# Two-layer GNN kernel: order of the grouped layer-norm work on ScalarE in the first block, and of the row-max transposes and reductions in the second

A Trainium2 kernel in raw Bass, reviewed for correctness before it was run.

## The reference

~~~python
import numpy as np
import jax
import jax.numpy as jnp
def _softmax(x, axis=-1):
    return jax.nn.softmax(x, axis=axis)
def _gelu(x):
    return jax.nn.gelu(x, approximate=True)
def _silu(x):
    return jax.nn.silu(x)
def _sigmoid(x):
    return jax.nn.sigmoid(x)
def _layernorm(x, axis=-1, eps=1e-5):
    m = jnp.mean(x, axis=axis, keepdims=True)
    v = jnp.var(x, axis=axis, keepdims=True)
    return (x - m) / jnp.sqrt(v + eps)
def _scatter_add(tgt, idx, src, axis=0):
    return tgt.at[idx].add(src)
def _segment_sum(src, seg, n):
    return jax.ops.segment_sum(src, seg, n)
kernel_name = 'mk_adj_preln_d2_adj_512_ac8174'
def setup_inputs(seed: int = 0):
    np.random.seed(seed)
    _w = jnp.asarray
    def _rec_inputs():
        import jax
        import jax.numpy as jnp
        _gk = jax.random.key(seed)
        x = -0.0002928 + 1 * jax.random.normal(jax.random.fold_in(_gk, 1), (3327, 512), jnp.float32)
        _a = jax.random.bernoulli(jax.random.fold_in(_gk, 2), 0.00961827, (3327, 3327))
        _a = jnp.logical_or(_a, jnp.eye(3327, dtype=bool))
        _af = _a.astype(jnp.float32)
        adj = _af
        return x, adj
    x, adj = _rec_inputs()
    def _L0_gnn_setup():
        import jax, jax.numpy as jnp
        import numpy as np
        N = 8192
        F_IN = 512
        F_OUT = 512
        DENSITY = 0.01
        key = jax.random.key(seed)
        k_x, k_adj, k_w, k_b = jax.random.split(key, 4)
        input_features = jax.random.normal(k_x, (N, F_IN), dtype=jnp.float32)
        adj = (jax.random.uniform(k_adj, (N, N)) < DENSITY).astype(jnp.float32)
        idx = jnp.arange(N)
        adj = adj.at[idx, idx].set(1.0)
        W = jax.random.normal(k_w, (F_IN, F_OUT), dtype=jnp.float32) / np.sqrt(F_IN)
        b = jax.random.normal(k_b, (F_OUT,), dtype=jnp.float32) * 0.01
        return {'input_features': input_features, 'adj': adj, 'W': W, 'b': b}
    _L0_gnn_all = _L0_gnn_setup()
    _L0_gnn_in = {k: v for k, v in _L0_gnn_all.items() if k in ('W', 'b', )}
    del _L0_gnn_all
    def _L1_gnn_setup():
        import jax, jax.numpy as jnp
        import numpy as np
        N_HEADS = 4
        N_HIDDEN = 512
        SLOPE = 0.01
        NEG = -1000000000.0
        key = jax.random.key(seed)
        k1, k2, k3, k4 = jax.random.split(key, 4)
        N, F_IN = (8192, 512)
        h = jax.random.normal(k1, (N, F_IN), dtype=jnp.float32)
        W = jax.random.normal(k2, (F_IN, N_HIDDEN * N_HEADS), dtype=jnp.float32) * 0.05
        a = jax.random.normal(k3, (N_HEADS, 2 * N_HIDDEN, 1), dtype=jnp.float32) * 0.05
        adj_mat = jnp.where(jax.random.uniform(k4, (N, N)) < 0.01, 0.0, NEG).astype(jnp.float32)
        return {'h': h, 'adj_mat': adj_mat, 'W': W, 'a': a}
    _L1_gnn_all = _L1_gnn_setup()
    _L1_gnn_in = {k: v for k, v in _L1_gnn_all.items() if k in ('W', 'a', )}
    del _L1_gnn_all
    return {
        "x": x,
        "adj": adj,
        "L0_gnn_W": _L0_gnn_in["W"],
        "L0_gnn_b": _L0_gnn_in["b"],
        "L1_gnn_W": _L1_gnn_in["W"],
        "L1_gnn_a": _L1_gnn_in["a"],
    }
def reference(x, adj, L0_gnn_W, L0_gnn_b, L1_gnn_W, L1_gnn_a):
    import jax
    import jax.numpy as jnp
    def _L0_gnn_ref(input_features, adj, W, b):
        import jax, jax.numpy as jnp
        import numpy as np
        N = 8192
        F_IN = 512
        F_OUT = 512
        DENSITY = 0.01
        A = (adj != 0).astype(input_features.dtype)
        hidden = input_features @ W + b
        deg = jnp.sum(A, axis=0)
        return A @ hidden / deg[:, None]
    def _L1_gnn_ref(h, adj_mat, W, a):
        import jax, jax.numpy as jnp
        import numpy as np
        N_HEADS = 4
        N_HIDDEN = 512
        SLOPE = 0.01
        NEG = -1000000000.0
        N = h.shape[0]
        ht = (h @ W).reshape(N, N_HEADS, N_HIDDEN).transpose(1, 0, 2)
        a_src = a[:, :N_HIDDEN, 0]
        a_dst = a[:, N_HIDDEN:, 0]
        src = jnp.einsum('hnd,hd->hn', ht, a_src)
        dst = jnp.einsum('hnd,hd->hn', ht, a_dst)
        e = jax.nn.leaky_relu(src[:, :, None] + dst[:, None, :], SLOPE) + adj_mat[None]
        att = jax.nn.softmax(e, axis=-1)
        h_prime = jnp.einsum('hij,hjd->hid', att, ht)
        return h_prime.mean(axis=0)
    h = jnp.maximum(_layernorm(x, axis=-1), 0.0)
    x = x + _L0_gnn_ref(h, adj, L0_gnn_W, L0_gnn_b)
    h = jnp.maximum(_layernorm(x, axis=-1), 0.0)
    x = x + _L1_gnn_ref(h, adj, L1_gnn_W, L1_gnn_a)
    return x
_drawn_inputs = setup_inputs
def setup_inputs(seed=0):
    import zlib
    import numpy as np
    out = dict(_drawn_inputs(seed))
    spreads = {}
    factors = {'L0_gnn_b': 6.089, 'L1_gnn_a': 5.031}
    for name, (base, spread) in spreads.items():
        noise = np.random.default_rng([zlib.crc32(name.encode()), seed]).standard_normal(out[name].shape)
        drawn = base * np.exp(spread * noise) if base else spread * noise
        out[name] = jnp.asarray(drawn.astype(out[name].dtype))
    for name, factor in factors.items():
        out[name] = (out[name] * factor).astype(out[name].dtype)
    return out
~~~

## The kernel before

This version deadlocked:

~~~text
DeadlockException: Deadlock detected!
simulate(): machine quiescent with 21 timeline(s) still parked — deadlock:
  core 0 I-15545: parked on SemWait { wait: SyncWait { sync_type: semaphore, id: 131, ant_name: Some("mx_done"), wait_mode: sem_ge_reg, wait_value: None, wait_reg: Some("SP_tmp_81") }, receive_overhead_ns: 0 }
  core 0 I-15685: parked on SemWait { wait: SyncWait { sync_type: semaphore, id: 133, ant_name: Some("a_ready"), wait_mode: sem_ge_reg, wait_value: None, wait_reg: Some("PE_tmp_2863") }, receive_overhead_ns: 12 }
  core 0 I-16554: parked on DeviceAcquire { device: Engine { engine: Pool, component: WAIT_STAGE }, role: OTHER, parts: DeviceParts { mask: 65535, mode: 0 } }
  core 0 I-2576: parked on SemWait { wait: SyncWait { sync_type: semaphore, id: 100, ant_name: Some("s_var"), wait_mode: sem_ge_imm, wait_value: Some(4), wait_reg: None }, receive_overhead_ns: 8 }
  core 0 I-2578: parked on DeviceAcquire { device: Engine { engine: Activation, component: WAIT_STAGE }, role: OTHER, parts: DeviceParts { mask: 65535, mode: 0 } }
  core 0 I-400: parked on SemWait { wait: SyncWait { sync_type: semaphore, id: 121, ant_name: Some("s_wmx"), wait_mode: sem_ge_imm, wait_value: Some(1), wait_reg: None }, receive_overhead_ns: 35 }
  core 0 I-402: parked on DeviceAcquire { device: Engine { engine: Pool, component: WAIT_STAGE }, role: OTHER, parts: DeviceParts { mask: 65535, mode: 0 } }
[cut]
~~~

Parts that the change does not touch are left out, as marked.

~~~python
from contextlib import ExitStack
import concourse.bass as bass
from concourse import mybir
F32 = mybir.dt.float32
F16 = mybir.dt.float16
ALU = mybir.AluOpType
ACT = mybir.ActivationFunctionType
AX_X = mybir.AxisListType.X
RMAX = bass.bass_isa.ReduceOp.max
N = 3327
P = 128
NT = (N + P - 1) // P
NP = NT * P
LASTP = N - (NT - 1) * P
D = 512
KT = D // P
H = 4
PAIRS = NT // 2
BW = 512
NB = (NP + BW - 1) // BW
FULL = NP // BW
LASTW = NP - FULL * BW
IT = BW // P
EPS = 1e-5
SLOPE = 0.01
HS = 2.0 ** 11
PS = 2.0 ** 15
ZS = 2.0 ** -27
WS = 2.0 ** 15
COEF = 1.0 / (ZS * HS * WS * H)
TINY = 1e-30
LOWEST = -3.0e38
ADJ_RING = 4
A_RING = 2
T_RING = 3
HL_RING = 3
# ... lines 37 to 48 left out
def gnn_kernel(nc, x, adjT, W0, b0, W1, a1, out):
    x1_dram = nc.dram_tensor("x1_dram", (NP, D), F32, kind="Internal").ap()
    rows_dram = nc.dram_tensor("rows_dram", (2 * H + 1, NP), F32, kind="Internal").ap()
# ... lines 52 to 54 left out
    with ExitStack() as ctx:
        def sb(name, size, dt):
            return ctx.enter_context(nc.sbuf_tensor(name, [P, size], dt))
        def sem(name):
            return ctx.enter_context(nc.semaphore(name))
# ... lines 60 to 134 left out
        vv4 = vv[:].rearrange("p (q h t) -> p q h t", q=2, h=H)
        rows3 = rows[:].rearrange("p (r t) -> p r t", t=NT)
        z_ps = ctx.enter_context(nc.psum_tensor("z_ps", [P, KT, 512], F32))
        o_ps = ctx.enter_context(nc.psum_tensor("o_ps", [P, 3, 512], F32))
        c_ps = ctx.enter_context(nc.psum_tensor("c_ps", [P, 512], F32))
# ... lines 140 to 154 left out
        def ln_scalars(dve, t0, t1, group):
# ... lines 156 to 163 left out
            nc.vector.scalar_tensor_tensor(out=nb[:, c], in0=mv3[:, c, 0], scalar=-1.0, in1=rs[:, c],
                                           op0=ALU.mult, op1=ALU.mult).then_inc(s_ln, 1)
        def ln_sqrt(act, t0, t1, group):
            act.wait_ge(s_var, group + 1)
            nc.scalar.activation(sd[:, t0:t1], ve[:, t0:t1], ACT.Sqrt).then_inc(s_sqrt, 1)
        groups0 = [(0, 4), (4, 10), (10, 18), (18, NT)]
        x_in = [sem(f"x_in{c}") for c in range(len(groups0))]
        w_in = [sem(f"w_in{k}") for k in range(KT)]
        a_in = sem("a_in")
# ... lines 173 to 199 left out
        with nc.Block() as block:
            @block.sync
            def _(sp):
                def load(b, p, slot, turn):
                    W = width(b)
# ... lines 205 to 212 left out
                def block_loads(b, first=0):
# ... lines 214 to 218 left out
                    load(b, PAIRS - 1, 0, PAIRS // ADJ_RING)
                for c, (t0, t1) in enumerate(groups0):
                    sp.dma_start(xs[:, t0:t1, :], x_t[:, t0:t1, :]).then_inc(x_in[c], 16)
                for slot in range(ADJ_RING):
# ... lines 223 to 259 left out
            def _(dve):
# ... lines 261 to 268 left out
                def pair(b, p, slot, turn):
                    W = width(b)
# ... lines 271 to 279 left out
                    for u in range(2):
                        dve.wait_ge(mx_done, g * 2 + MX0 + u)
                        nc.vector.tensor_tensor(adj_max[:, cols], adj_max[:, cols], adj_ring[:, slot, u, 0:W],
                                                ALU.max).then_inc(mx_done, 1)
                        dve.wait_ge(a_ready, g * 2 + u + 1)
                        dve.wait_ge(cnt_done, g * 2 + u + 1)
# ... lines 286 to 296 left out
                def evacuate(b):
                    W = width(b)
# ... lines 299 to 308 left out
                def stats(c):
                    t0, t1 = groups0[c]
                    dve.wait_ge(x_in[c], 16)
                    for t in range(t0, t1):
                        nc.vector.bn_stats(bst3[:, t], xs[:, t]).then_inc(s_bst, 1)
                    ln_stats(dve, t0, t1, s_bst, s_mv)
                    ln_scalars(dve, t0, t1, c)
                def first_block(c):
                    t0, t1 = groups0[c]
                    for p in range(t0 // 2, t1 // 2):
                        dve.wait_ge(h0_hi, p + 1)
                        nc.vector.tensor_tensor(h16[:, 1, 2 * p:2 * p + 2], xs[:, 2 * p:2 * p + 2],
                                                h16[:, 0, 2 * p:2 * p + 2], ALU.subtract).then_inc(h0_lo, 1)
                        if p == 0:
                            dve.wait_ge(s_const, 2)
                        pair(0, p, p % ADJ_RING, p // ADJ_RING)
                def w1_chunk(n):
                    k, h = n // H, n % H
                    if h == 0:
                        dve.wait_ge(w_in[k], 16)
                    nc.vector.tensor_reduce(wmx[:, n:n + 1], w_raw[:, k, h], AX_X, ALU.max,
                                            apply_absolute_value=True).then_inc(s_wred, 1)
                    for r in (2 * h, 2 * h + 1):
                        link(dve, nc.vector.tensor_tensor_reduce(
                            out=w_scaled, in0=w_raw[:, k, h], in1=a_bc[:, r], scale=1.0, scalar=0.0,
                            op0=ALU.mult, op1=ALU.add, accum_out=wa3[:, k, r:r + 1]))
                def w1_scale():
                    dve.wait_ge(s_wmax, 1)
                    link(dve, nc.vector.tensor_scalar(wmax[:], wmax[:], TINY, None, ALU.max))
                    link(dve, nc.vector.reciprocal(wsc[:], wmax[:]))
                    nc.vector.tensor_scalar(coef0[:], wmax[:], COEF, None, ALU.mult)
                    link(dve, nc.vector.tensor_scalar(invalid[:], valid[:, NT - 1:NT], -1.0, 1.0, ALU.mult,
                                                      ALU.add))
                    nc.vector.tensor_scalar(wsc[:], wsc[:], WS, None, ALU.mult).then_inc(s_wsc, 1)
                stats(0)
                stats(1)
                for c in range(len(groups0)):
                    first_block(c)
                    if c + 2 < len(groups0):
                        stats(c + 2)
                dve.wait_ge(b0_in, 16)
                for p in range(3):
                    pair(1, p, p, 0)
                evacuate(0)
                dve.wait_ge(a_in, 16)
                for p in range(3, PAIRS):
                    w1_chunk(p - 3)
                    pair(1, p, p % ADJ_RING, p // ADJ_RING)
                head(2)
                evacuate(1)
                for p in range(PAIRS - 3, KT * H):
                    w1_chunk(p)
                dve.wait_ge(s_wred, KT * H)
                nc.vector.tensor_reduce(wmx1[:], wmx, AX_X, ALU.max).then_inc(s_wmx, 1)
                for b in (2,):
                    rest(b)
                    head(b + 1)
                    w1_scale()
                    evacuate(b)
                with dve.Fori(3, FULL - 1) as b:
                    rest(b)
                    head(b + 1)
                    evacuate(b)
                for b in (FULL - 1, FULL):
                    rest(b)
                    if b < FULL:
                        head(b + 1)
                    evacuate(b)
            @block.scalar
            def _(act):
                def relu(c):
                    t0, t1 = groups0[c]
                    act.wait_ge(s_ln, c + 1)
                    for t in range(t0, t1):
                        nc.scalar.activation(xs[:, t], xs[:, t], ACT.Relu, bias=nb[:, t:t + 1],
                                             scale=rs[:, t:t + 1]).then_inc(h0_relu, 1)
                        if t % 2:
                            act.wait_ge(h0_relu, t + 1)
                            nc.scalar.activation(h16[:, 0, t - 1:t + 1], xs[:, t - 1:t + 1],
                                                 ACT.Copy).then_inc(h0_hi, 1)
                def degrees(b, p):
                    W = width(b)
                    Wv = W if W == BW else W - (NP - N)
                    g = b * PAIRS + p
                    for u in range(2):
                        act.wait_ge(a_ready, g * 2 + u + 1)
                        act.wait_ge(a_act, g * 2 + u + 2 * A_RING - 1)
                        nc.scalar.activation(junk[:, u, 0:Wv], a_ring[:, g % A_RING, u, 0:Wv], ACT.Copy,
                                             accum_out=degp3[:, bass.ds(p * 2 + u, 1), b]).then_inc(a_act, 1)
                def evacuate(b):
                    W = width(b)
                    act.wait_ge(o0_done, b * IT + 1)
                    for k in range(KT):
                        if k < KT - 1:
                            act.wait_ge(s0_bank, b * (KT - 1) + k + 1)
                        else:
                            act.wait_ge(a_pe, (b + 1) * PAIRS + A_RING)
                        nc.scalar.activation(s0t[:, k, 0:W], z_ps[:, k, 0:W], ACT.Copy,
                                             scale=1.0 / HS).then_inc(s0_out, 1)
                for c in range(2):
                    ln_sqrt(act, *groups0[c], c)
                    relu(c)
                for c, (t0, t1) in enumerate(groups0):
                    if c + 2 < len(groups0):
                        ln_sqrt(act, *groups0[c + 2], c + 2)
                    for p in range(t0 // 2, t1 // 2):
                        degrees(0, p)
                    if c + 2 < len(groups0):
                        relu(c + 2)
                evacuate(0)
                with act.Fori(1, FULL) as b:
                    with act.Fori(0, PAIRS) as p:
                        degrees(b, p)
                    evacuate(b)
                with act.Fori(0, PAIRS) as p:
                    degrees(FULL, p)
                evacuate(FULL)
            @block.tensor
            def _(pe):
                def pair(b, p, first=False, last=False, evacuated=None):
                    W = width(b)
                    g = b * PAIRS + p
                    if isinstance(b, int) and b == 0:
                        pe.wait_ge(h0_lo, p + 1)
                    pe.wait_ge(a_ready, g * 2 + 2)
                    for k in range(KT):
                        if evacuated is not None:
                            pe.wait_ge(s0_out, evacuated * KT + k + 1)
                        for u in range(2):
                            for s in range(2):
                                mm = nc.tensor.matmul(
                                    z_ps[:, k, 0:W], h16[:, s, p * 2 + u, k * P:(k + 1) * P],
                                    a_ring[:, g % A_RING, u, 0:W], start=first and u == 0 and s == 0,
                                    stop=last and u == 1 and s == 1)
                        if k == KT - 1:
                            mm.then_inc(a_pe, 1)
                        elif last:
                            mm.then_inc(s0_bank, 1)
                def project(b):
                    W = width(b)
                    n = W // P
                    pe.wait_ge(cnt_done, (b + 1) * NT + 1)
                    pe.wait_ge(cnt_sb, b + 1)
                    for it in range(n):
                        mm = nc.tensor.matmul(c_ps[:, it:it + 1], adj_cnt[:, bass.ds(b * BW + it * P, P)], ones16[:],
                                              start=True, stop=True)
                    mm.then_inc(cnt_ps, 1)
                    pe.wait_ge(s0_out, (b + 1) * KT)
                    for it in range(n):
                        f = b * IT + it
                        pe.wait_ge(o0_out, f + 1)
                        for k in range(KT):
                            mm = nc.tensor.matmul(o_ps[:, it % 2], s0t[:, k, it * P:(it + 1) * P], w0_sb[:, k],
                                                  start=k == 0, stop=k == KT - 1)
                        mm.then_inc(o0_done, 1)
                pe.wait_ge(w0_in, 16)
                pair(0, 0, first=True)
                def body(b):
                    with pe.Fori(1, PAIRS - 1) as p:
                        pair(b, p)
                    pair(b, PAIRS - 1, last=True)
                    pair(b + 1, 0, first=True, evacuated=b)
                    project(b)
                body(0)
                with pe.Fori(1, FULL - 1) as b:
                    body(b)
                for b in (FULL - 1, FULL):
                    with pe.Fori(1, PAIRS - 1) as p:
                        pair(b, p)
                    pair(b, PAIRS - 1, last=True)
                    if b < FULL:
                        pair(b + 1, 0, first=True, evacuated=b)
                    project(b)
        x_in1 = [sem(f"x_in1_{s}") for s in range(3)]
        x1_ready = sem("x1_ready")
        x1_bst = sem("x1_bst")
        s_mv1 = sem("s_mv1")
        x1_out = sem("x1_out")
        mt_ps = sem("mt_ps")
        mt_red = sem("mt_red")
        st1_ready = sem("st1_ready")
        st1_split = sem("st1_split")
        hi1_done = sem("hi1_done")
        tr_ps = sem("tr_ps")
        tr_sb = sem("tr_sb")
        sd_ps = sem("sd_ps")
        s_dmx = sem("s_dmx")
        s_dall = sem("s_dall")
        s_dn = sem("s_dn")
        s_vv = sem("s_vv")
        s_uarg = sem("s_uarg")
        s_uexp = sem("s_uexp")
        s_rows = sem("s_rows")
        rt_ps = sem("rt_ps")
        rt_sb = sem("rt_sb")
        rows_out = sem("rows_out")
        groups1 = [(0, 6), (6, 12), (12, 20), (20, NT)]
        NR = 2 * H + 1
        RH = NR * NT // 2
        max_groups = [(t, min(t + IT, NT)) for t in range(0, NT, IT)]
        row_stage = row_reg[:, 0:2 * P].rearrange("p (a i) -> p a i", a=2)
        with nc.Block() as block:
            @block.sync
            def _(sp):
                def load(p, slot, turn):
                    if not (isinstance(turn, int) and turn == 0):
                        sp.wait_ge(x1_ready, p * 2 - 4)
                    sp.dma_start(x_ring[:, slot], x_t[:, bass.ds(p * 2, 2), :]).then_inc(x_in1[slot], 16)
                def store(p):
                    sp.wait_ge(x1_ready, p * 2 + 2)
                    sp.dma_start(x1_t[:, bass.ds(p * 2, 2), :], xs[:, bass.ds(p * 2, 2)]).then_inc(x1_out, 16)
                for p in range(3):
                    load(p, p, 0)
                with sp.Fori(1, PAIRS // 3) as turn:
                    for slot in range(3):
                        load(turn * 3 + slot, slot, turn)
                        store(turn * 3 + slot - 3)
                load(PAIRS - 1, 0, PAIRS // 3)
                for p in range(PAIRS - 4, PAIRS):
                    store(p)
                sp.wait_ge(rt_sb, 2)
                rows_v = rows_dram.rearrange("r (t i) -> (r t) i", i=P)
                for a in range(2):
                    sp.dma_start(rows_v[a * RH:(a + 1) * RH, :], row_stage[0:RH, a]).then_inc(rows_out, 16)
                sp.wait_ge(rows_out, 32)
                sp.wait_ge(x1_out, 16 * PAIRS)
            @block.gpsimd
            def _(pool):
                pool.wait_ge(s_dmx, 1)
                nc.gpsimd.partition_all_reduce(dall[:], dmx[:], P, RMAX).then_inc(s_dall, 1)
            @block.scalar
            def _(act):
                def transposed(t):
                    act.wait_ge(tr_ps, t + 1)
                    if t >= 6:
                        act.wait_ge(sd_ps, t - 5)
                    nc.scalar.activation(ht_ring[:, t % 6], o_ps[:, t % 3]
                                         .rearrange("p (k i) -> p k i", k=KT), ACT.Copy).then_inc(tr_sb, 1)
                for c, (t0, t1) in enumerate(groups1):
                    ln_sqrt(act, t0, t1, len(groups0) + c)
                    act.wait_ge(s_ln, len(groups0) + c + 1)
                    for t in range(t0, t1):
                        p = t // 2
                        if t % 2 == 0 and p >= 4:
                            act.wait_ge(st1_split, p - 3)
                            act.wait_ge(tr_ps, 2 * (p - 3))
                        nc.scalar.activation(ln1_stage[:, p % 4, t % 2], xs[:, t], ACT.Relu, bias=nb[:, t:t + 1],
                                             scale=rs[:, t:t + 1]).then_inc(st1_ready, 1)
                        if t % 2:
                            act.wait_ge(st1_ready, t + 1)
                            nc.scalar.activation(h16[:, 0, t - 1:t + 1], ln1_stage[:, p % 4],
                                                 ACT.Copy).then_inc(hi1_done, 1)
                        if t > 0:
                            transposed(t - 1)
                transposed(NT - 1)
                for h in range(H):
                    act.wait_ge(s_dn, h + 1)
                    for q, f in ((0, 1.0), (1, SLOPE)):
                        nc.scalar.activation(vv4[:, q, h], dn3[:, h], ACT.Exp, scale=f).then_inc(s_vv, 1)
                act.wait_ge(s_uarg, 2 * H)
                nc.scalar.activation(rows[:, 0:2 * H * NT], rows[:, 0:2 * H * NT], ACT.Exp).then_inc(s_uexp, 1)
                for a in range(2):
                    act.wait_ge(rt_ps, a + 1)
                    nc.scalar.activation(row_stage[0:RH, a], o_ps[0:RH, a, 0:P], ACT.Copy).then_inc(rt_sb, 1)
            @block.tensor
            def _(pe):
                for n, (t0, t1) in enumerate(max_groups):
                    if n >= KT:
                        pe.wait_ge(mt_red, n - KT + 1)
                    for t in range(t0, t1):
                        mm = nc.tensor.transpose(z_ps[:, n % KT, (t - t0) * P:(t - t0 + 1) * P],
                                                 adj_max[:, t * P:(t + 1) * P], ident[:])
                    mm.then_inc(mt_ps, 1)
                def scores(t):
                    pe.wait_ge(tr_sb, t + 1)
                    for k in range(KT):
                        mm = nc.tensor.matmul(c_ps[:, t * 2 * H:(t + 1) * 2 * H], ht_ring[:, t % 6, k], wa3[:, k],
                                              start=k == 0, stop=k == KT - 1)
                    mm.then_inc(sd_ps, 1)
                for t in range(NT):
                    pe.wait_ge(st1_ready, t + 1)
                    if t >= 3:
                        pe.wait_ge(tr_sb, t - 2)
                    for k in range(KT):
                        mm = nc.tensor.transpose(o_ps[:, t % 3, k * P:(k + 1) * P],
                                                 ln1_stage[:, (t // 2) % 4, t % 2, k * P:(k + 1) * P], ident[:])
                    mm.then_inc(tr_ps, 1)
                    if t >= 1:
                        scores(t - 1)
                scores(NT - 1)
                pe.wait_ge(s_rows, 1)
                pe.wait_ge(tr_sb, NT)
                for a in range(2):
                    nc.tensor.transpose(o_ps[0:RH, a, 0:P], rows[:, a * RH:(a + 1) * RH],
                                        ident[:]).then_inc(rt_ps, 1)
            @block.vector
            def _(dve):
                link(dve, nc.vector.tensor_reduce(deg[:], degp3, AX_X, ALU.add))
                link(dve, nc.vector.tensor_tensor(deg[:, NT - 1:NT], deg[:, NT - 1:NT], invalid[:], ALU.add))
                link(dve, nc.vector.reciprocal(rdeg[:], deg[:]))
                def x1_pair(p, slot, turn):
                    dve.wait_ge(x_in1[slot], (turn + 1) * 16)
                    for u in range(2):
                        t = p * 2 + u
                        nc.vector.scalar_tensor_tensor(out=xs[:, t], in0=xs[:, t], scalar=rdeg[:, bass.ds(t, 1)],
                                                       in1=x_ring[:, slot, u], op0=ALU.mult,
                                                       op1=ALU.add).then_inc(x1_ready, 1)
                    for u in range(2):
                        t = p * 2 + u
                        dve.wait_ge(x1_ready, t + 1)
                        nc.vector.bn_stats(bst3[:, t], xs[:, t]).then_inc(x1_bst, 1)
                def split(c):
                    t0, t1 = groups1[c]
                    for p in range(t0 // 2, t1 // 2):
                        dve.wait_ge(hi1_done, p + 1)
                        nc.vector.tensor_tensor(h16[:, 1, 2 * p:2 * p + 2], ln1_stage[:, p % 4],
                                                h16[:, 0, 2 * p:2 * p + 2], ALU.subtract).then_inc(st1_split, 1)
                for c, (t0, t1) in enumerate(groups1):
                    for p in range(t0 // 2, t1 // 2):
                        x1_pair(p, p % 3, p // 3)
                    ln_stats(dve, t0, t1, x1_bst, s_mv1)
                    if c > 0:
                        split(c - 1)
                    ln_scalars(dve, t0, t1, len(groups0) + c)
                for n, (t0, t1) in enumerate(max_groups):
                    dve.wait_ge(mt_ps, n + 1)
                    nc.vector.tensor_reduce(rows3[:, 2 * H, t0:t1],
                                            z_ps[:, n % KT, 0:(t1 - t0) * P].rearrange("p (t i) -> p t i", i=P),
                                            AX_X, ALU.max).then_inc(mt_red, 1)
                split(len(groups1) - 1)
                dve.wait_ge(sd_ps, NT)
                link(dve, nc.vector.tensor_scalar(sdc, c_ps[:, 0:NT * 2 * H], 1.0 / HS, None, ALU.mult))
                nc.vector.tensor_reduce(dmx[:], sdc.rearrange("p (t r) -> p r t", r=2 * H), AX_X,
                                        ALU.max).then_inc(s_dmx, 1)
                dve.wait_ge(s_dall, 1)
                for h in range(H):
                    nc.vector.tensor_scalar(dn3[:, h], sdc3[:, :, 2 * h + 1], dall[:, 2 * h + 1:2 * h + 2], None,
                                            ALU.subtract).then_inc(s_dn, 1)
                for h in range(H):
                    link(dve, nc.vector.tensor_scalar(qq[:], sdc3[:, :, 2 * h], dall[:, 2 * h + 1:2 * h + 2], None,
                                                      ALU.add))
                    link(dve, nc.vector.scalar_tensor_tensor(out=lk[:], in0=qq[:], scalar=SLOPE, in1=qq[:],
                                                             op0=ALU.mult, op1=ALU.max))
                    nc.vector.tensor_tensor(rows3[:, 2 * h], qq[:], lk[:], ALU.subtract).then_inc(s_uarg, 1)
                    nc.vector.scalar_tensor_tensor(out=rows3[:, 2 * h + 1], in0=qq[:], scalar=SLOPE, in1=lk[:],
                                                   op0=ALU.mult, op1=ALU.subtract).then_inc(s_uarg, 1)
                    dve.wait_ge(s_uarg, 2 * h + 2)
                dve.wait_ge(s_vv, 2 * H)
                link(dve, nc.vector.tensor_scalar(vv[:].rearrange("p (r t) -> p r t", t=NT)[:, :, NT - 1],
                                                  vv[:].rearrange("p (r t) -> p r t", t=NT)[:, :, NT - 1],
                                                  valid[:, NT - 1:NT], None, ALU.mult))
                dve.wait_ge(s_uexp, 1)
                nc.vector.tensor_scalar(rows[:, 0:2 * H * NT], rows[:, 0:2 * H * NT], PS, None,
                                        ALU.mult).then_inc(s_rows, 1)
        u_in = [sem(f"u_in{h}") for h in range(H)]
        e_in = [sem(f"e_in{p}") for p in range(PAIRS)]
        mb_in = sem("mb_in")
        x1_in = sem("x1_in")
        out_st = sem("out_st")
        e_here = sem("e_here")
        e_sub = sem("e_sub")
        e_ready = sem("e_ready")
        t1_ready = sem("t1_ready")
        stt_done = sem("stt_done")
        p_ready = sem("p_ready")
        acc_done = sem("acc_done")
        hi_ready = sem("hi_ready")
        lo_ready = sem("lo_ready")
        hl_free = sem("hl_free")
        z_bank = sem("z_bank")
        z_hi = sem("z_hi")
        z_lo = sem("z_lo")
        rs_ps = sem("rs_ps")
        rs_sb = sem("rs_sb")
        rinv_done = sem("rinv_done")
        o_done = sem("o_done")
        o_out = sem("o_out")
        LOOP0, LOOP1 = 5, PAIRS - 2
        E_LATE = PAIRS - LOOP1
        assert LOOP1 - LOOP0 + (LOOP1 - LOOP0 + 1) == PAIRS
        def seg_next(b, h):
            return (b, h + 1) if h < H - 1 else ((b + 1, 0) if not isinstance(b, int) or b < FULL else None)
        def o_before(b, h):
            if isinstance(b, int) and b == FULL:
                return FULL * H * IT + h * (LASTW // P)
            return (b * H + h) * IT
        def e_of(b, h, p):
            looped = not isinstance(p, int)
            if h == 0 and isinstance(b, int) and b == 0:
                return (b, p + 1) if looped or p < PAIRS - 1 else None
            if h == 0:
                return (b, p + E_LATE) if looped or p == LOOP0 - 1 else None
            if h == H - 1 and (not isinstance(b, int) or b < FULL):
                return (b + 1, p - LOOP0) if looped else None
            return None
        def blocks(eng, body, first=0):
            for b in range(first):
                body(b)
            with eng.Fori(first, FULL - 1) as b:
                body(b)
            body(FULL - 1)
            body(FULL)
        with nc.Block() as block:
            @block.sync
            def _(sp):
                def load_u(b, h):
                    W = width(b)
                    sp.dma_start(u_bc[:, h, :, 0:W], rows_dram[2 * h:2 * h + 2, bass.ds(b * BW, W)]
                                 .partition_broadcast(P)).then_inc(u_in[h], 16)
                def load_max(b):
                    W = width(b)
                    sp.dma_start(max_bc[:, 0:W], rows_dram[2 * H, bass.ds(b * BW, W)]
                                 .partition_broadcast(P)).then_inc(mb_in, 16)
                def load_e(b, p):
                    W = width(b)
                    sp.dma_start(e_blk[:, bass.ds(p * 2, 2), 0:W],
                                 adj_t[:, bass.ds(p * 2, 2), bass.ds(b * BW, W)]).then_inc(e_in[p], 16)
                def load_x1(b):
                    n = width(b) // P
                    sp.dma_start(out_acc[:, 0:n], x1_t[:, bass.ds(b * IT, n), :]).then_inc(x1_in, 16)
                def store(b):
                    sp.wait_ge(o_out, (b + 1) * H * IT + 2 if not isinstance(b, int) or b < FULL
                               else FULL * H * IT + H * LASTW // P + 2)
                    if isinstance(b, int) and b == FULL:
                        r0 = FULL * BW
                        sp.dma_start(out[r0:r0 + P, :], out_acc[:, 0]).then_inc(out_st, 16)
                        sp.dma_start(out[r0 + P:N, :], out_acc[0:LASTP, 1]).then_inc(out_st, 16)
                    else:
                        sp.dma_start(out[bass.ds(b * BW, BW), :].rearrange("(t p) d -> p t d", p=P),
                                     out_acc[:, 0:IT]).then_inc(out_st, 16)
                load_max(0)
                load_u(0, 0)
                for p in range(PAIRS):
                    load_e(0, p)
                for h in range(1, H):
                    load_u(0, h)
                load_x1(0)
                def body(b):
                    if not isinstance(b, int) or b < FULL:
                        nxt = b + 1
                        for h in range(H - 1):
                            sp.wait_ge(p_ready, (b * H + h + 1) * PAIRS)
                            load_u(nxt, h)
                        sp.wait_ge(e_sub, (b + 1) * NT)
                        load_max(nxt)
                        for p in range(PAIRS):
                            sp.wait_ge(p_ready, (b * H + H - 1) * PAIRS + p + 1)
# ... lines 756 to 774 left out
            def _(act):
                def exp_e(b, p):
                    W = width(b)
# ... lines 778 to 780 left out
                def t1(b, h, p):
                    W = width(b)
# ... lines 783 to 789 left out
                def step(b, h, p, after=None):
                    W = width(b)
# ... lines 792 to 801 left out
                def evacuate(b, h):
                    W = width(b)
                    q = b * H + h
                    act.wait_ge(o_done, o_before(b, h) + 1)
                    for k in range(KT):
                        if k < KT - 1:
                            act.wait_ge(z_bank, q * (KT - 1) + k + 1)
                        else:
                            act.wait_ge(hl_free, (q + 1) * PAIRS + HL_RING)
                        nc.scalar.activation(z16[:, 0, k, 0:W], z_ps[:, k, 0:W], ACT.Copy,
                                             scale=ZS).then_inc(z_hi, 1)
                def segment(b, h):
# ... lines 814 to 834 left out
            def _(dve):
# ... lines 836 to 841 left out
                def lo_part(b, h, p):
                    W = width(b)
# ... lines 844 to 847 left out
                def accumulate(b, h, p):
                    W = width(b)
# ... lines 850 to 859 left out
                def subtract_max(b, p):
                    W = width(b)
# ... lines 862 to 865 left out
                def step(b, h, p, before=None):
                    W = width(b)
# ... lines 868 to 870 left out
                    for u in range(2):
                        dve.wait_ge(t1_ready, g * 2 + u + 1)
                        tu = t_ring[:, g % T_RING, u, 0:W]
                        nc.vector.scalar_tensor_tensor(out=tu, in0=u_bc[:, h, 1, 0:W],
                                                       scalar=vv4[:, 1, h, bass.ds(p * 2 + u, 1)], in1=tu,
                                                       op0=ALU.mult, op1=ALU.max).then_inc(stt_done, 1)
                    if before:
                        lo_part(*before)
# ... lines 879 to 886 left out
                def evacuate_z(b, h):
                    W = width(b)
                    q = b * H + h
                    for k in range(KT):
                        dve.wait_ge(z_hi, q * KT + k + 1)
                        nc.vector.scalar_tensor_tensor(out=z16[:, 1, k, 0:W], in0=z_ps[:, k, 0:W], scalar=ZS,
                                                       in1=z16[:, 0, k, 0:W], op0=ALU.mult,
                                                       op1=ALU.subtract).then_inc(z_lo, 1)
# ... lines 895 to 947 left out
            def _(pe):
                def pair(b, h, p, first=False, last=False, before=None):
                    W = width(b)
# ... lines 951 to 953 left out
                    for k in range(KT):
                        if before is not None:
                            pe.wait_ge(z_lo, before * KT + k + 1)
                        for u in range(2):
                            hk = [h16[:, s, p * 2 + u, k * P:(k + 1) * P] for s in range(2)]
                            for n, (hs, ps) in enumerate(((0, 0), (0, 1), (1, 0))):
                                mm = nc.tensor.matmul(z_ps[:, k, 0:W], hk[hs], hl_ring[:, r, ps, u, 0:W],
                                                      start=first and u == 0 and n == 0,
                                                      stop=last and u == 1 and n == 2)
# ... lines 963 to 966 left out
                def project(b, h):
                    W = width(b)
# ... lines 969 to 978 left out
                    for it in range(n):
                        pe.wait_ge(o_out, o_before(b, h) + 2 + (it >= 3))
                        for k in range(KT):
                            for m, (zs, ws) in enumerate(((0, 0), (0, 1), (1, 0))):
                                mm = nc.tensor.matmul(o_ps[:, it % 3], z16[:, zs, k, it * P:(it + 1) * P],
                                                      w16[:, k, h, ws], start=k == 0 and m == 0,
# ... lines 985 to 999 left out
def kernel(x, adj, L0_gnn_W, L0_gnn_b, L1_gnn_W, L1_gnn_a):
# ... lines 1001 to 1016 left out
    args = [nc.dram_tensor(name, a.shape, mybir.dt.from_np(a.dtype), kind="ExternalInput").ap()
            for name, a in arrays.items()]
    out = nc.dram_tensor("out_dram", (N, D), F32, kind="ExternalOutput").ap()
# ... lines 1020 to 1023 left out
~~~

## The change

The change moves the waits that let engines block each other. In the first block, ScalarE now sums the degrees of group `c` before it asks for the square root of group `c + 2`, so the `a_ring` slots VectorE needs are released first. In the second block, the seven row-max transposes and their reductions are split. Four fill the four `z_ps` banks up front, and the other three run after the score matmuls, when their banks are free again.

~~~diff
--- before.py
+++ after.py
@@ -408,13 +408,12 @@
                 for c in range(2):
                     ln_sqrt(act, *groups0[c], c)
                     relu(c)
                 for c, (t0, t1) in enumerate(groups0):
-                    if c + 2 < len(groups0):
-                        ln_sqrt(act, *groups0[c + 2], c + 2)
                     for p in range(t0 // 2, t1 // 2):
                         degrees(0, p)
                     if c + 2 < len(groups0):
+                        ln_sqrt(act, *groups0[c + 2], c + 2)
                         relu(c + 2)
                 evacuate(0)
                 with act.Fori(1, FULL) as b:
                     with act.Fori(0, PAIRS) as p:
@@ -571,15 +570,18 @@
                     act.wait_ge(rt_ps, a + 1)
                     nc.scalar.activation(row_stage[0:RH, a], o_ps[0:RH, a, 0:P], ACT.Copy).then_inc(rt_sb, 1)
             @block.tensor
             def _(pe):
-                for n, (t0, t1) in enumerate(max_groups):
+                def transpose_max(n):
+                    t0, t1 = max_groups[n]
                     if n >= KT:
                         pe.wait_ge(mt_red, n - KT + 1)
                     for t in range(t0, t1):
                         mm = nc.tensor.transpose(z_ps[:, n % KT, (t - t0) * P:(t - t0 + 1) * P],
                                                  adj_max[:, t * P:(t + 1) * P], ident[:])
                     mm.then_inc(mt_ps, 1)
+                for n in range(KT):
+                    transpose_max(n)
                 def scores(t):
                     pe.wait_ge(tr_sb, t + 1)
                     for k in range(KT):
                         mm = nc.tensor.matmul(c_ps[:, t * 2 * H:(t + 1) * 2 * H], ht_ring[:, t % 6, k], wa3[:, k],
@@ -595,8 +597,10 @@
                     mm.then_inc(tr_ps, 1)
                     if t >= 1:
                         scores(t - 1)
                 scores(NT - 1)
+                for n in range(KT, len(max_groups)):
+                    transpose_max(n)
                 pe.wait_ge(s_rows, 1)
                 pe.wait_ge(tr_sb, NT)
                 for a in range(2):
                     nc.tensor.transpose(o_ps[0:RH, a, 0:P], rows[:, a * RH:(a + 1) * RH],
@@ -616,8 +620,14 @@
                     for u in range(2):
                         t = p * 2 + u
                         dve.wait_ge(x1_ready, t + 1)
                         nc.vector.bn_stats(bst3[:, t], xs[:, t]).then_inc(x1_bst, 1)
+                def reduce_max(n):
+                    t0, t1 = max_groups[n]
+                    dve.wait_ge(mt_ps, n + 1)
+                    nc.vector.tensor_reduce(rows3[:, 2 * H, t0:t1],
+                                            z_ps[:, n % KT, 0:(t1 - t0) * P].rearrange("p (t i) -> p t i", i=P),
+                                            AX_X, ALU.max).then_inc(mt_red, 1)
                 def split(c):
                     t0, t1 = groups1[c]
                     for p in range(t0 // 2, t1 // 2):
                         dve.wait_ge(hi1_done, p + 1)
@@ -629,13 +639,10 @@
                     ln_stats(dve, t0, t1, x1_bst, s_mv1)
                     if c > 0:
                         split(c - 1)
                     ln_scalars(dve, t0, t1, len(groups0) + c)
-                for n, (t0, t1) in enumerate(max_groups):
-                    dve.wait_ge(mt_ps, n + 1)
-                    nc.vector.tensor_reduce(rows3[:, 2 * H, t0:t1],
-                                            z_ps[:, n % KT, 0:(t1 - t0) * P].rearrange("p (t i) -> p t i", i=P),
-                                            AX_X, ALU.max).then_inc(mt_red, 1)
+                for n in range(KT):
+                    reduce_max(n)
                 split(len(groups1) - 1)
                 dve.wait_ge(sd_ps, NT)
                 link(dve, nc.vector.tensor_scalar(sdc, c_ps[:, 0:NT * 2 * H], 1.0 / HS, None, ALU.mult))
                 nc.vector.tensor_reduce(dmx[:], sdc.rearrange("p (t r) -> p r t", r=2 * H), AX_X,
@@ -652,8 +659,10 @@
                     nc.vector.tensor_tensor(rows3[:, 2 * h], qq[:], lk[:], ALU.subtract).then_inc(s_uarg, 1)
                     nc.vector.scalar_tensor_tensor(out=rows3[:, 2 * h + 1], in0=qq[:], scalar=SLOPE, in1=lk[:],
                                                    op0=ALU.mult, op1=ALU.subtract).then_inc(s_uarg, 1)
                     dve.wait_ge(s_uarg, 2 * h + 2)
+                for n in range(KT, len(max_groups)):
+                    reduce_max(n)
                 dve.wait_ge(s_vv, 2 * H)
                 link(dve, nc.vector.tensor_scalar(vv[:].rearrange("p (r t) -> p r t", t=NT)[:, :, NT - 1],
                                                   vv[:].rearrange("p (r t) -> p r t", t=NT)[:, :, NT - 1],
                                                   valid[:, NT - 1:NT], None, ALU.mult))
~~~

## The check

The check is the build for the chip, then a run in the instruction-level simulator with its race detector on. The run must end, and the outputs must be finite and agree with the reference within bounds. The ways it can end:

A. it passes
B. a data race: two accesses to the same memory (SBUF, PSUM or DRAM) that nothing orders, a PSUM bank conflict among them
C. a semaphore race: a wait that different increments can meet, or an increment or clear that is not ordered with a wait and can change what the wait sees
D. deadlock or hang: instructions wait on each other for ever, whether the build finds the cycle, the simulator stops, or the run times out
E. NaN or inf turns up in an output or on the way
F. wrong values: finite, but they differ from the reference by more than the check allows
G. a read of memory that was never written or still holds another tile's data, or an access out of bounds
H. the build refuses the kernel: no space, an operand or instruction that the hardware rules do not allow, or a check of the builder such as low-precision accumulation
I. the chip stops the program with an error

## The review, before the run

Constants: NT=26, PAIRS=13, KT=4, A_RING=2, FULL=6. `max_groups` has seven entries, the last being (24, 26).

**First block, ScalarE against VectorE.** VectorE runs stats 0, stats 1, first_block(0), stats 2, first_block(1), stats 3, first_block(2), first_block(3). The old ScalarE order waited for `s_var` 4 before `degrees(0, 2..4)`. VectorE's pair 4 needs pair 2's slot back, and stats 3 comes after it; that is the cycle in the report.

In the new order:
- c=0 runs degrees 0–1, then sqrt 2. Sqrt 2 needs only stats 2, which follows pairs 0–1. Those pairs use the two initially free slots.
- c=1 runs degrees 2–4, then sqrt 3. Pairs 2, 3 and 4 need degrees 0, 1 and 2, all issued earlier.
- c=2 runs degrees 5–8. Pairs 5 and 6 need degrees 3 and 4, already done; pairs 7 and 8 need 5 and 6.
- `h0_hi` for each first_block comes from a relu group that finishes before it is needed.

The cycle is gone. The `s_var`, `s_sqrt` and `s_ln` order by group is unchanged.

**Block hand-over.** PE issues `pair(b + 1, 0, first=True, evacuated=b)` before `project(b)`. VectorE issues three pairs of the next block before `evacuate(b)`. ScalarE evacuates `z_ps` before the next degrees. No circular wait appears in the lines shown.

**Second block, PE.** `transpose_max(0..3)` waits for nothing and fills banks 0–3. The ht transposes follow, so `tr_ps` can rise. Formerly PE stopped at n=4 on `mt_red` while VectorE sat in `split`, behind ScalarE's `transposed(0)`. Walking the four groups:
- `split(0)` needs `hi1_done` 3, reached at t=5.
- ScalarE at p=4, 5 needs `st1_split` 1, 2; `split(0)` gives 3.
- At p=6..9 it needs 3..6; `split(1)` gives 6.
- At p=10..12 it needs 7..9; `split(2)` gives 10.
- `ln_stats` of group c precedes `split(c - 1)`, so ScalarE's next `s_var` wait is met.

**Tail.** VectorE does reductions 0–3, then `split(3)`, then waits `sd_ps` 26. PE reaches 26 without needing `mt_red`. PE's n=4, 5, 6 wait for `mt_red` 1, 2, 3, already present. VectorE's last reductions wait for `mt_ps` 5–7. ScalarE's `s_vv` and `s_uexp` do not depend on these. Each count is met once.

**PSUM.** `pe.wait_ge(mt_red, n - KT + 1)` orders the read of bank n%4 before its rewrite, and `mt_ps` orders the reverse. The Trainium skill's PSUM page requires separation by bank and quadrant, and this gives it. The `o_ps` ring of three is held by `tr_sb`. `c_ps` is read only after the last `scores`.

**rows.** The reductions write columns 208–233. ScalarE's Exp and the PS scaling touch 0–207, so they are disjoint. PE reads after `s_rows`, which is attached to a later VectorE instruction. Increments 4–7 of `mt_red` are awaited by no one, so this relies on in-order VectorE completion. That is a cross-engine hand-over, not the same-engine read-after-write hazard of the skill's VectorE page, and the old code relied on it too.

**Rings.** `ht_ring` reuse waits for `sd_ps` t−5. `ln1_stage` reuse waits for both `st1_split` and `tr_ps`. `x_ring` reuse waits for `x1_ready`. All are sound.

**Numerics, shapes.** The arithmetic is unchanged. The last max group reads 256 columns, all written.

**Least trust.** PE now reads `adj_max[:, 2048:]` after ScalarE has written `ht_ring`. If the hidden allocations overlay those buffers, the new order reads overwritten data. The names suggest that some regions are shared (`row_reg`). `row_stage` itself is safe, being written only after `rt_ps`. The third block and the seeded semaphores are largely hidden, and the deadlocked run never reached that block.

Chances: A 62%, B 10%, C 3%, D 13%, E 1%, F 5%, G 3%, H 2%, I 1%.

Forecast: A

## The result

The version passed the check.

## Why

Two reorderings arrive together, and the check passed with both. The earlier run decides only the first; the need for the second is read from code.

**First block.** In the old ScalarE order at c=1, `ln_sqrt(act, *groups0[c + 2], c + 2)` stood before `degrees(0, p)` for pairs 2 to 4. In the VectorE order, `first_block(1)`, which handles pairs 2 to 4, stands before `stats(3)`. ScalarE therefore waited at `act.wait_ge(s_var, group + 1)` for 4, which only group 3's statistics raise. The report shows this wait: `s_var` with `wait_value: Some(4)`. With `A_RING = 2`, pair 4 reuses the slot of pair 2, which `degrees(0, 2)` reads, and that call stood behind the wait.

The lines that raise `s_var` and that make VectorE wait for the slot are left out. The parked `mx_done` and `a_ready` waits agree with a stopped VectorE.

After the change, degrees 0–1 precede the wait for `s_var` 3, and degrees 2–4 precede the wait for 4. Each square root now asks only for statistics that VectorE can reach with slots already released. Leaving the c=1 square root in front would have restored the cycle.

**Second block.** In the old PE order, all seven row-max groups stood before the first ht transpose. In the old VectorE order, all reductions stood after the group loop, and so after `split(0)` to `split(2)`. In the ScalarE order, `transposed(0)` stands after the work of t=1 and before t=2.

By that order PE would wait at n=4 for `mt_red` 1. VectorE, in `split(0)`, would wait for `hi1_done` 2. ScalarE would wait for `tr_ps` 1, which PE had not begun to produce. This cycle closes in printed lines but was not run, since the old version stopped earlier.

Now PE runs `for n in range(KT):` first, and those four groups meet no semaphore wait. Groups 4 to 6 follow `scores(NT - 1)`. They wait for `mt_red` 1, 2 and 3, which VectorE supplies without needing them. Taking one more group in the first PE loop would have brought the cycle back. Placing the last three after `pe.wait_ge(s_rows, 1)` would also have hung, because `reduce_max(4)` stands before the instruction that raises `s_rows`.

**`z_ps` banks.** Groups 4, 5 and 6 reuse banks 0, 1 and 2. `pe.wait_ge(mt_red, n - KT + 1)` holds each write until the matching reduction has read. `dve.wait_ge(mt_ps, n + 1)` holds each reduction until its transposes are done. Dropping the `mt_red` wait would have left the rewrite of the bank unordered against its read.

**`rows`.** The moved reductions write columns 224 to 233, and the second half that PE transposes covers 117 to 233. Before that read PE waits for `s_rows`, raised by a later VectorE instruction on columns 0 to 207, and for `tr_sb`, raised by ScalarE; the reductions raise neither. Increments 4 to 7 of `mt_red` have no printed waiter. A `link` call and two waits stand between; the body of `link` is left out. The race detector accepted this order, so it is enough for the check.

**Numerics.** The same operations run on the same operands, and the sums are not regrouped.

**Not settled.** No run has only one of the two reorderings. Which buffers share storage is in omitted allocation lines; the pass shows that no race was found there and that the outputs agreed, not how the buffers are laid out.

## On a chip

No chip run is shown. The Trainium skill's page "ScalarE: Activation LUTs" gives sqrt and exp loose generation budgets, and both stand in this kernel's layer norm and softmax. Whether the `rows` hand-over through a later VectorE instruction holds under the chip's timing is settled by nothing shown.

## The review in hindsight

The forecast was right. The deciding step was to walk both blocks with counts instead of accepting the new order: square root 3 was placed after degrees 2–4, and `st1_split` was followed from 3 to 6 to 10 against ScalarE's needs. That left deadlock, the most likely failure after such an edit, without a closed cycle in the printed code.

The tail was also closed with numbers: `mt_red` 1, 2 and 3 come from reductions that stand before VectorE's wait for `sd_ps` 26, and `sd_ps` 26 needs none of them. The review's "already present" says more than the order gives: nothing but the `mt_red` wait itself puts those reductions before PE's rewrite.

Another wording goes beyond the evidence. "Formerly PE stopped at n=4 on `mt_red`" reads as an event, but the reported run stopped in the first block, so this second cycle is a deduction and was not run. The place given least trust, a possible overlay of `adj_max` and `ht_ring`, could not be checked from the printed lines; the race detector found nothing there.

## What to carry to other kernels

When a deadlock report names one wait, fix that cycle and then walk the later blocks too: the run stops at the first cycle and says nothing of those behind it. For each wait that is moved, list what stands before it on its own engine and what its producer needs, with ring depths in numbers. When a loop over more groups than there are banks is split and the banks are read later, take up front no more than the banks hold, and check that the rest keep their wait for the bank's reader and stand before any wait that depends on them.
